# A change to a kernel

A Trainium2 kernel in Tile. Each change is traced through the code before it is run; then its result is given, and at the end why.

## The inputs

From the reference program:

~~~python
kernel_name = 'mk_adj_preln_d4_adj_64_1405c8'
~~~

The reference program's inputs, by name, type and shape:

~~~text
x: float32 [8, 2048, 64]
adj: float32 [2048, 2048]
L0_gnn_embedding: float32 [2048, 16]
L0_gnn_weight: float32 [16, 3, 64, 64]
L0_gnn_bias: float32 [16, 64]
L1_gnn_intervention_value: float32 [1, 64]
L1_gnn_W1: float32 [64, 128]
L1_gnn_b1: float32 [64]
L1_gnn_W2: float32 [64, 64]
L1_gnn_b2: float32 [64]
L2_gnn_w_nl: float32 [64, 2]
L2_gnn_b_nl: float32 [64]
L2_gnn_w_out: float32 [64, 64]
L2_gnn_b_out: float32 [64]
L3_gnn_a: float32 [128, 1]
~~~

## The kernel

This version passes the check below. Parts that the changes do not touch are left out, as marked.

~~~python
from contextlib import ExitStack, nullcontext
import concourse.bass as bass
import concourse.tile as tile
from concourse import mybir
from concourse.masks import make_identity
from concourse._compat import with_exitstack
F32 = mybir.dt.float32
F32R = mybir.dt.float32r
BF16 = mybir.dt.bfloat16
I32 = mybir.dt.int32
U8 = mybir.dt.uint8
AF = mybir.ActivationFunctionType
ALU = mybir.AluOpType
AX = mybir.AxisListType
EPS = 1e-5
ALPHA = 0.2
THRESHOLD = 0.5
INV_SQRT2 = 2.0 ** -0.5
KR, QE, CAP = 80.0, 50.0, 26.0
def kernel_body(tc: tile.TileContext, *args):
    nc = tc.nc
    with tc.tile_pool(name="flagp", bufs=1) as flagp:
        flag = flagp.tile([1, 1], I32, name="flag")
        uniform_path(tc, flag, *args)
        other = nc.values_load(flag[0:1, 0:1], min_val=0, max_val=1)
        with tc.If(other > 0):
            general_path(tc, *args)
@with_exitstack
def uniform_path(
# ... lines 30 to 36 left out
    bias: bass.AP,
    iv: bass.AP,
    w1: bass.AP,
    b1: bass.AP,
# ... lines 41 to 48 left out
):
    nc = tc.nc
    P = 128
    B, N, C = x.shape
    NP = B // 2
    NCH = N // P
    NB = N // 512
    D, K = weight.shape[0], weight.shape[1]
    DG = 512 // C
    G2 = 2 * NCH
    dram = ctx.enter_context(tc.tile_pool(name="dram", bufs=1, space=bass.MemoryType.DRAM))
    pro, prx = ExitStack(), ExitStack()
    psums = [pro.enter_context(tc.tile_pool(name="psump", bufs=1, space=bass.MemoryType.PSUM))]
    consts = ctx.enter_context(tc.tile_pool(name="consts", bufs=1))
    adjp = ctx.enter_context(tc.tile_pool(name="adjp", bufs=1))
    small = ctx.enter_context(tc.tile_pool(name="small", bufs=2))
    work = ctx.enter_context(tc.tile_pool(name="work", bufs=2))
    BT = adjp.tile([P, NCH, N], F32R, name="BT")
    xs = [dram.tile([P, NCH, 2 * C], F32, name=f"xs{p}") for p in range(NP)]
    hs = [dram.tile([P, NCH, 2 * C], F32, name=f"hs{p}") for p in range(NP)]
    crowD = dram.tile([1, N], F32, name="crowD")
    biasD = dram.tile([P, NCH, C], F32, name="biasD")
    t1D = dram.tile([P, N], F32, name="t1D")
    MD = dram.tile([N, N], BF16, name="MD")
    def bank(tag, name):
        return psums[-1].tile([P, 512], F32, tag=tag, name=name)
    def keep_warm(tag, times):
        warm = bank(tag, "warm")
        for _ in range(times):
            nc.tensor.matmul(warm[:, :P], ones, ones, start=True, stop=True)
    def block(tag, name, bufs):
        return work.tile([P, 4, 2 * C], F32, tag=tag, name=name, bufs=bufs)
    ident = consts.tile([P, P], F32, name="ident")
    nc.gpsimd.memset(ident, 0.0)
    order = [nc.gpsimd.affine_select(
        out=ident, in_=ident, compare_op=ALU.not_equal, fill=1.0, base=0,
        pattern=[[-1, P]], channel_multiplier=1,
    )]
    ones = consts.tile([P, P], F32, name="ones")
    nc.vector.memset(ones, 1.0)
    mhalf = consts.tile([P, 8], F32, name="mhalf")
    nc.gpsimd.memset(mhalf, -0.5)
    def part(nb):
        return slice(4 * nb, 4 * nb + 4)
    def rows_of(a, m):
        return a.rearrange("(b p t) n -> b t p n", p=P, t=4)[m // 4, m % 4]
    def runs_of(a, p, nb):
        return a[2 * p:2 * p + 2].rearrange("e (b p t) c -> b p e (t c)", p=P, t=4)[nb]
    def runs(acc):
        return acc.rearrange("p j f -> p (j f)").rearrange("p (e r) -> p e r", e=2)
    def nodes(acc):
        return acc.rearrange("p j f -> p (j f)").rearrange("p (e j c) -> p j e c", e=2, c=C)
    def load_x(layer, p, nb, queue=nc.sync):
        acc = block("acc", f"acc_{layer}_{p}_{nb}", 2)
        fill_x(acc, layer, p, nb, queue)
        return acc
    def fill_x(acc, layer, p, nb, queue=nc.sync):
        if layer == 0:
            return queue.dma_start(runs(acc), runs_of(x, p, nb))
        return queue.dma_start(acc, xs[p][:, part(nb), :])
    def load_h(p, nb, name, pool):
        t = pool.tile([P, 4, 2 * C], F32, tag="hb", name=f"hb_{name}", bufs=2 if lastp else 3)
        (nc.sync if lastp else nc.scalar).dma_start(t, hs[p][:, part(nb), :])
        return t
    def load_crow(nb, name, tag="crow"):
        t = work.tile([P, 512], F32, tag=tag, name=f"crow_{name}", bufs=2)
        nc.sync.dma_start(t, crowD[:, nb * 512:(nb + 1) * 512].to_broadcast([P, 512]))
        return t
    def groups(t):
        return t.rearrange("p j (b c) -> p (j b) c", b=2)
    def split(t):
        return t.rearrange("p j (b c) -> p j b c", b=2)
    def each(t):
        return t.rearrange("p (j b) -> p j b", b=2)
# ... lines 123 to 126 left out
    def norm_stages(xt, name, done, out_):
        z = block("z", f"z_{name}", 3)
        g = groups(z)
        mean = small.tile([P, 8], F32, name="mean")
        nc.vector.tensor_reduce(each(mean), nodes(xt), axis=AX.X, op=ALU.add)
        for e in range(2):
            firsts.append(nc.vector.scalar_tensor_tensor(
                split(z)[:, :, e], each(mean)[:, :, e, None].to_broadcast([P, 4, C]), -1.0 / C,
                nodes(xt)[:, :, e], op0=ALU.mult, op1=ALU.add
            ))
        sq = block("sq", f"sq_{name}", 1)
        squares.append(nc.scalar.activation(sq, z, AF.Square))
        yield
        var = small.tile([P, 8], F32, name="var", bufs=3)
        nc.vector.tensor_reduce(var, groups(sq), axis=AX.X, op=ALU.add)
        variances.append(
            nc.vector.tensor_scalar(var, var, 1.0 / C, EPS, op0=ALU.mult, op1=ALU.add)
        )
        rstd = small.tile([P, 8], F32, name="rstd", bufs=3)
        powers.append(nc.gpsimd.tensor_tensor(rstd, var, mhalf, op=ALU.pow))
        yield
        h = z if out_ is None else out_
        scales.append(nc.vector.scalar_tensor_tensor(
            groups(h), g, 0.0, rstd[:, :, None].to_broadcast([P, 8, C]), op0=ALU.max, op1=ALU.mult
        ))
        done(h)
        yield
    def norm_relu(xt, name, done, out_=None):
        n = norm_stages(xt, name, done, out_)
        next(n)
        pending.append([n, 2])
    def go_on():
        with tc.issue_after(ahead.pop().ins) if ahead else nullcontext():
            for e in list(pending):
                next(e[0])
                e[1] -= 1
                if e[1] == 0:
                    pending.remove(e)
        ahead.clear()
        if later:
            later.pop(0)()
    def all_done():
        while pending:
            go_on()
    copies = []
    lastp = []
    def halves(src, name, pool=None, later=None):
        pool, bufs = (work, 6) if pool is None else (pool, 4)
        Hq = pool.tile([P, 4, 2 * C], F32R, tag="H", name=f"H_{name}", bufs=bufs)
        Lq = pool.tile([P, 4, 2 * C], F32R, tag="L", name=f"L_{name}", bufs=bufs)
        Hv, Lv = (split(a) if len(src.shape) == 4 else a for a in (Hq, Lq))
        copies.append(nc.scalar.copy(Hv, src))
        def rest():
            lows.append(nc.vector.tensor_tensor(Lv, src, Hv.bitcast(F32), op=ALU.subtract))
        rest() if later is None else later.append(rest)
        return Hq, Lq
    def scaled(ps, out, crow):
        crow, to = (a.rearrange("p (t q) -> p t q", t=4) for a in (crow, out))
        ahead.append(nc.vector.tensor_tensor(
            to, ps.rearrange("p (q t) -> p t q", t=4), crow, op=ALU.mult
        ))
        products.append(ahead[-1])
        return out
    def product(hl, nb, name, out, crow, fill={}, tag="mm"):
        ps = bank(tag, f"bv_{name}")
        chunks(ps, hl, nb, range(NCH), fill)
        return scaled(ps, out, crow)
    def chunks(ps, hl, nb, ms, fill={}):
        for m in ms:
            for i in range(2):
                nc.tensor.matmul(
                    ps, hl[m // 4][i][:, m % 4, :], BT[:, m, nb * 512:(nb + 1) * 512],
                    start=(m == 0 and i == 0), stop=(m == NCH - 1 and i == 1),
                )
            if m in fill:
                fill[m]()
    def transposed(src, name):
        pt = psums[-1].tile([P, 4, P], F32, tag="tr", name=f"pt_{name}")
        for t in range(4):
            nc.tensor.transpose(pt[:, t, :], src(t), ident)
        return pt
    def to_feat(h, out, name):
        pt = transposed(lambda t: h[:, t, :], name)
        nc.scalar.copy(out, pt.rearrange("p t n -> p (t n)"))
        return out
    l0 = ExitStack()
    l0t = ctx.enter_context(tc.tile_pool(name="l0t", bufs=1))
    l0f = []
    def term(k, name):
        pool = l0t if k == 1 else l0f[0]
        return pool.tile([P, 512], F32, tag=f"t{k}", name=name, bufs=(2, 4, 1)[k])
    def norm_0(p, nb, also=None, xt=None):
        def done(z):
            if also is not None:
                also(z)
            stored.append(
                (nc.gpsimd if xt is None else nc.scalar).dma_start(hs[p][:, part(nb), :], z)
            )
        if xt is not None:
            return norm_stages(xt, f"0_{p}_{nb}", done, None)
        norm_relu(load_x(0, p, nb), f"0_{p}_{nb}", done)
    l0p = l0.enter_context(tc.tile_pool(name="l0p", bufs=1))
    wt = l0p.tile([P, K, D * C], F32, name="wt")
    prox = prx.enter_context(tc.tile_pool(name="prox", bufs=1))
    emb = consts.tile([P, NCH, D], F32, name="emb")
    norm_order = tuple((p, nb) for nb in range(NB) for p in range(2))
    x01, loads = [], []
    def load_x01(queue):
        p, nb = norm_order[len(x01)]
        nm = f"x_{p}_{nb}"
        if p == 1:
            t = term(1, nm).rearrange("p (j f) -> p j f", j=4)
        else:
            t = block("acc" if nb < 2 else "crow", nm, 2)
        loads.append(fill_x(t, 0, p, nb, queue))
        x01.append(t)
    def spare(tag, name):
        return work.tile([P, 512], F32, tag=tag, name=name, bufs=6)
    BTf = BT.bitcast(F32)
    cols = consts.tile([P, NCH, 1], F32, name="cols")
    def load_dg(q):
        loads.append(nc.gpsimd.dma_start(dg[q], bass.AP(
            tensor=adj.tensor, offset=adj.offset + 4 * q * (P * N + P),
            ap=[[N, P], [P * N + P, 4], [1, P]],
        )))
    def make_cols(q):
        for t in range(4):
            nc.vector.scalar_tensor_tensor(
                dg[q][:, t, :], dg[q][:, t, :], 1.0, ident,
                op0=ALU.mult, op1=ALU.mult, accum_out=cols[:, 4 * q + t, :],
            )
    def load_adj(m):
        loads.append(nc.gpsimd.dma_start(BT[:, m, :], rows_of(adj, m)))
    def load_wt(k):
        loads.append(nc.gpsimd.dma_start(
            wt[:C, k, :].rearrange("i (d o) -> i d o", d=D),
            weight[:, k].rearrange("d i o -> i d o"),
        ))
    def pool_loads(behind, what):
        order.append(behind)
        for f, i in what:
            with tc.issue_after(order[-1].ins):
                f(i)
            order.append(loads[-1])
    def behind_a(f, made):
        with tc.issue_after(chain_a[-1].ins) if chain_a else nullcontext():
            f()
        chain_a.append(made[-1])
    def sign(m):
        def half(hf):
            part_ = slice(hf * (N // 2), (hf + 1) * (N // 2))
            signs.append(nc.scalar.activation(BT[:, m, part_], BTf[:, m, part_], AF.Sign))
        for hf in range(2):
            behind_a(lambda: half(hf), signs)
    crows = []
    def make_crow(nb):
        pg = transposed(lambda t: cols[:, 4 * nb + t, :].to_broadcast([P, P]), f"c_{nb}")
        tag = "crow" if nb < 2 else "acc"
        crow = work.tile([P, 512], F32, tag=tag, name=f"crow_{nb}", bufs=2)
        nc.vector.tensor_copy(
            crow.rearrange("p (t q) -> p t q", t=4),
            pg.rearrange("p t n -> p (t n)").rearrange("p (q t) -> p t q", t=4),
        )
        nc.gpsimd.dma_start(crowD[:, nb * 512:(nb + 1) * 512], crow[0:1, :])
        crows.append(crow)
# ... lines 292 to 294 left out
    mask = prox.tile([P, 8, 1], F32, name="mask")
    bias8 = prox.tile([P, 1, C], F32, name="bias8")
    def load_emb(_):
        loads.append(nc.gpsimd.dma_start(
            emb.rearrange("p (b t) d -> p b (t d)", t=4),
            embedding.rearrange("(b p t) d -> p b (t d)", p=P, t=4),
        ))
    def load_bias(_):
        loads.append(nc.gpsimd.dma_start(bias8, bass.AP(
            tensor=bias.tensor, offset=bias.offset, ap=[[0, P // D], [C, D], [1, C]]
        )))
    def make_mask():
        nc.gpsimd.memset(mask, 1.0)
        for base, step, sign_ in ((0, -D, 1), (D - 1, D, -1)):
            last = nc.gpsimd.affine_select(
                out=mask[:, :, 0], in_=mask[:, :, 0], compare_op=ALU.is_ge, fill=0.0,
                base=base, pattern=[[step, 8]], channel_multiplier=sign_,
            )
        return last
    def turn_emb(last):
        pe = bank("tr", "pe")
        with tc.issue_after(last.ins):
            for g in range(2):
                nc.tensor.transpose(
                    pe[:, g * P:(g + 1) * P],
                    emb[:, 8 * g:8 * g + 8, :].rearrange("p j d -> p (j d)"), ident,
                )
        chain_v.append(nc.vector.tensor_copy(eT[:, :2 * P], pe[:, :2 * P]))
    def bias_products(last):
        for g in range(2):
            pb = bank("tr", f"pb_{g}")
            with tc.issue_after(last.ins):
                nc.tensor.matmul(pb, eT[:, g * P:(g + 1) * P], bd, start=True, stop=True)
            chain_v.append(nc.vector.tensor_copy(bnb[g], pb))
            nc.gpsimd.dma_start(
                biasD[:, 8 * g:8 * g + 8, :], bnb[g].rearrange("p (j c) -> p j c", c=C)
            )
    def back(src, p, nb):
        pt = transposed(lambda t: src[:, t * P:(t + 1) * P], f"t1_{p}_{nb}")
        return halves(pt, f"t1_{p}_{nb}")
    def term1(p, hl, behind):
        t1T, hl1 = [], []
        def go_back(nb):
            hl1.append(back(t1T[nb], p, nb))
        for nb in range(NB):
# ... lines 340 to 353 left out
    def behind_v(f):
        with tc.issue_after(chain_v[-1].ins) if chain_v else nullcontext():
            f()
    def low():
        behind_v(rests.pop(0))
        chain_v.append(lows[-1])
    norms = []
    def stage(k, i):
        p, nb = norm_order[k]
# ... lines 363 to 375 left out
    def norm_block(k):
        stage(k, 0)
        sign(2 * k - 2)
        sign(2 * k - 1)
        low()
        stage(k, 1)
        stage(k, 2)
    def step(p, m, banks):
        for i in range(2):
            for nb, ps in enumerate(banks):
                last = nc.tensor.matmul(
                    ps, hls[p][m // 4][i][:, m % 4, :], BT[:, m, nb * 512:(nb + 1) * 512],
                    start=(m == 0 and i == 0), stop=(m == NCH - 1 and i == 1),
                )
        return last
    banks = [[bank(f"b{4 * p + nb}", f"bv_{p}_{nb}a") for nb in range(4 - p)] for p in range(2)]
    keep_warm("tr", 34)
    for _ in range(2):
# ... lines 394 to 440 left out
            def columns():
                for q in range(NB):
                    make_cols(q)
# ... lines 444 to 455 left out
        wt_load = nc.sync.dma_start(wt[C:, k, :], wt[:C, k, :])
    t1T, hl1 = [], []
    for nb in range(NB):
        t1T.append(scaled(banks[0][nb], term(1, f"t1T_0_0_{nb}"), crows[nb]))
    def to_t1D(ps, nb):
        tx = work.tile([P, 512], F32, tag="z", name=f"t1T_0_1_{nb}a", bufs=3)
        scaled(ps, tx, crows[nb])
        nc.gpsimd.dma_start(t1D[:, nb * 512:(nb + 1) * 512], tx)
    def go_back(nb):
        hl1.append(back(t1T[nb], 0, nb))
    go_back(0)
    for nb in range(3):
        to_t1D(banks[1][nb], nb)
    h_first = spare("H", "h_first").rearrange("p (j f) -> p j f", j=4)
    nc.sync.dma_start(h_first, hs[0][:, part(0), :])
    nm = "0_1_3a"
    tx = work.tile([P, 512], F32, tag="z", name=f"t1T_{nm}", bufs=3)
# ... lines 473 to 488 left out
    l0f.append(l0.enter_context(tc.tile_pool(name="l0f", bufs=1)))
    l0q = l0.enter_context(tc.tile_pool(name="l0q", bufs=1))
    wD = dram.tile([P, 8, P], F32, name="wD")
    def fill_row(t, src):
        nc.sync.dma_start(
            t.rearrange("p (b c) -> p b c", b=2),
            bass.AP(tensor=src.tensor, offset=src.offset, ap=[[0, P], [0, 2], [1, C]]),
        )
    def col(src, width, name, t=None):
        t = consts.tile([P, width], F32, name=name) if t is None else t
        for hf in range(2):
            with tc.issue_after(wt_load.ins):
                nc.sync.dma_start(t[hf * C:(hf + 1) * C, :], src)
        return t
    b2r = l0q.tile([P, C], F32, name="b2r")
    with tc.issue_after(wt_load.ins):
        nc.sync.dma_start(b2r, b2[None, :].to_broadcast([P, C]))
    b1c = consts.tile([P, 1], F32, name="b1c")
    b1s = consts.tile([P, 1], F32, name="b1s")
    def make_weights():
        col(b1[:, None], 1, "b1c", b1c)
        b2c = col(b2[:, None], 1, "b2c")
        bnl = col(b_nl[:, None], 1, "bnl")
        wn = col(w_nl, 2, "wnl")
        ws = consts.tile([P, 1], F32, name="wsum")
        raw = block("z", "wz0", 3)
        nc.gpsimd.memset(raw, 0.0)
        for i, w in enumerate((w1[:, :C], w1[:, C:], w2, w_out)):
            for hf in range(2):
                hs_ = slice(hf * C, (hf + 1) * C)
                nc.sync.dma_start(raw[hs_, i, hs_], w)
        yield
        tr, pr = (block("z", f"wz{i}", 3) for i in (1, 2))
        nc.vector.tensor_copy(tr, transposed(lambda t: raw[:, t, :], "wT"))
        nc.vector.tensor_copy(w1e, tr[:, 1])
        ps = psums[-1].tile([P, 4, P], F32, tag="tr", name="wP")
        b2b, bnb = b2c.to_broadcast([P, P]), bnl.to_broadcast([P, P])
        pairs = ((raw[:, 2], tr[:, 0]), (raw[:, 2], tr[:, 1]), (b2b, tr[:, 1]), (bnb, tr[:, 3]))
        for i, (lhsT, rhs) in enumerate(pairs):
            nc.tensor.matmul(ps[:, i, :], lhsT, rhs, start=True, stop=True)
        nc.vector.tensor_copy(pr, ps)
        p1 = bank("tr", "wb1s")
        nc.tensor.matmul(p1[:, :1], tr[:, 0], b2c, start=True, stop=True)
        nc.vector.tensor_tensor(b1s, p1[:, :1], b1c, op=ALU.add)
        fill_row(raw[:, 0, :], b_out)
        nc.vector.tensor_tensor(pr[:, 3, :], pr[:, 3, :], raw[:, 0, :], op=ALU.add)
        with tc.issue_after(chain[-1].ins):
            nc.vector.tensor_scalar(wn, wn, INV_SQRT2, None, op0=ALU.mult)
            nc.vector.tensor_tensor(ws, wn[:, 0:1], wn[:, 1:2], op=ALU.add)
        nc.vector.tensor_scalar(tr[:, 3, :], tr[:, 3, :], ws, None, op0=ALU.mult)
        for hf in range(2):
            with tc.issue_after(wt_load.ins):
                nc.sync.dma_start(ivt[:, hf * C:(hf + 1) * C], iv)
        nc.gpsimd.dma_start(wD[:, 0:4], tr)
        nc.gpsimd.dma_start(wD[:, 4:8], pr)
        yield
    w1e = consts.tile([P, P], F32, name="w1e")
    ivt = consts.tile([1, P], F32, name="ivt")
    def feat(i, name):
        if i == 0:
            return term(1, name)
        return lastp[0].tile([P, 512], F32, tag="fm", name=name, bufs=4)
    two = (slice(0, C), slice(C, P))
    def back_two(fTs, wmat, name):
        ps = psums[-1].tile([P, 2, 512], F32, tag="big", name=f"bn_{name}")
        for i, fT in enumerate(fTs):
            for t in range(4):
                for hf in range(2):
                    for bb in range(2):
                        at = t * P + hf * C
                        nc.tensor.matmul(
                            ps[two[hf], bb, (4 * i + t) * C:(4 * i + t + 1) * C],
                            fT[two[bb], at:at + C], wmat[two[bb], two[bb]],
                            start=True, stop=True,
                        )
        return ps.rearrange("p b (t c) -> p t b c", c=C)
    def back_whole(fT, wmat, name):
        ps = bank("mm", f"bn_{name}").rearrange("p (t f) -> p t f", t=4)
        for t in range(4):
            nc.tensor.matmul(ps[:, t, :], fT[:, t * P:(t + 1) * P], wmat, start=True, stop=True)
        return ps
    items = [(1, p) for p in range(NP)] + [(2, p) for p in range(NP)]
    ops = {}
    relus = []
    def begin_next(n, q):
        if n >= len(items):
            return
        layer, p = items[n]
        nm = f"{layer}_{p}_{q}"
        hl, gT = ops.setdefault(n, ([], []))
        h = load_h(p, q, nm, lastp[0] if n else l0q)
        if layer == 2:
            hl.append(halves(h, nm))
            return
        if q == 0:
            with tc.issue_after(relus[-1].ins) if relus else nullcontext():
                nc.scalar.copy(h[0:1, 0, :], ivt)
        gT.append(to_feat(h, feat(0, f"gT_{nm}"), nm))
    def first_operand(q):
        begin_next(0, q)
        hl, gT = ops[0]
        hl.append(halves(back_whole(gT[q], w1e, f"u_{q}"), f"u_{q}"))
    def halve_two(n, q):
        if n < NP:
            hl, gT = ops[n]
            ps = back_two(gT[q:q + 2], w1e, f"u_{n}_{q}")
            for i in range(2):
                hl.append(halves(ps[:, 4 * i:4 * i + 4], f"u_{n}_{q + i}"))
    def rows4(r, times=4):
        return r.rearrange("p (b c) -> p b c", b=2)[:, None].to_broadcast([P, times, 2, C])
    def keep(p, nb, acc, name, more):
        norm_relu(acc, name, lambda z: nc.gpsimd.dma_start(hs[p][:, part(nb), :], z))
        nc.gpsimd.tensor_tensor(nodes(acc), nodes(acc), more, op=ALU.add)
        kept.append(nc.gpsimd.dma_start(xs[p][:, part(nb), :], acc))
    chain, kept = [], []
    def node_weights(p, nb, terms, between):
        acc = load_x(0, p, nb)
        bn = l0q.tile([P, 4, C], F32, name="bn", bufs=2)
        nc.sync.dma_start(bn, biasD[:, part(nb), :])
        odd = l0q.tile([P, 4, 2 * C], F32, name="odd")
        av, ov = nodes(acc), nodes(odd)
        for t in range(4):
            ts = slice(t * P, (t + 1) * P)
            for dg in range(D // DG):
                y = psums[-1].tile([P, 2, 512], F32, tag="big", name=f"y_{p}_{nb}_{t}_{dg}")
                for k in range(K):
                    for bb in range(2):
                        hs_ = slice(bb * C, (bb + 1) * C)
                        nc.tensor.matmul(
                            y[:, bb, :], terms[k][hs_, ts], wt[hs_, k, dg * 512:(dg + 1) * 512],
                            start=(k == 0), stop=(k == K - 1),
                        )
                for d in range(DG):
                    e = dg * DG + d
                    yd, ec = y[:, :, d * C:(d + 1) * C], emb[:, 4 * nb + t, e:e + 1]
                    xj = (av, ov)[d % 2][:, t]
                    old = xj if e != 1 else bn[:, t, None, :].to_broadcast([P, 2, C])
                    last = nc.vector.scalar_tensor_tensor(
                        xj, yd, ec, old, op0=ALU.mult, op1=ALU.add
                    )
            ahead.append(last)
            chain.append(last)
            go_on()
            between(nb, t)
        nc.vector.tensor_tensor(acc, acc, odd, op=ALU.add)
        keep(p, nb, acc, f"1_{p}_{nb}", b2r[:, None, None].to_broadcast([P, 4, 2, C]))
    def feat_0(p, q):
        h = h_first if p + q == 0 else load_h(p, q, f"f0_{p}_{q}", l0q)
        return to_feat(h, term(0, f"t0T_{p}_{q}"), f"0_{p}_{q}")
    first_t0 = []
    for p in range(NP):
        hl_next, t1T_next = [], []
        loaded = {}
        def load_next(q):
            nm = f"0_{p + 1}_{q}"
            if p == 0:
                loaded[q] = l0q.tile([P, 512], F32, tag="hb", name=f"t1b_{nm}", bufs=3)
                nc.scalar.dma_start(loaded[q], t1D[:, q * 512:(q + 1) * 512])
            elif p + 1 < NP:
                loaded[q] = load_h(p + 1, q, nm, l0q)
        def halve_next(q):
            if q in loaded:
                src = loaded.pop(q)
                with tc.issue_after(chain[-1].ins):
                    hl_next.append(
                        back(src, 1, q) if p == 0 else halves(src, f"0_{p + 1}_{q}")
                    )
        def between(nb, t):
            if 4 * p + nb + 1 == 4 * NP:
                first_operand(t)
            elif nb == 2 and t == 1:
                halve_next(0)
            elif nb == 3:
                halve_next(t + 1)
                if t == 0:
                    load_next(3)
        def reload_t1(q):
            t = term(1, f"t1T_0_1_{q}")
            nc.sync.dma_start(t, t1D[:, q * 512:(q + 1) * 512])
            t1T_next.append(t)
        if p > 1:
            steps = make_weights()
            def behind(nb):
                if p + 1 < NP:
                    norm_0(p + 1, nb)
                elif nb in (0, 2):
                    next(steps)
            t1T, hl1 = term1(p, hl, behind)
        for nb in range(NB):
            nm = f"0_{p}_{nb}b"
            crow = load_crow(nb, nm)
            t2T = product(
                hl1, nb, nm, term(2, f"t2T_{nm}"), crow,
                fill={12: lambda: first_t0.append(feat_0(0, 0))} if p + nb == 0 else {},
                tag="mm" if p + nb else "b6",
            )
            if p + nb == 0:
                t0T = first_t0[0]
            go_on()
            t0T_next = feat_0(*divmod(4 * p + nb + 1, 4)) if 4 * p + nb + 1 < 4 * NP else None
            if p + nb == 0:
                pro.close()
                psums.append(ctx.enter_context(
                    tc.tile_pool(name="psum", bufs=2, space=bass.MemoryType.PSUM)
                ))
            if nb == 3:
                load_next(2)
            node_weights(p, nb, (t0T, t1T[nb], t2T), between)
            t0T = t0T_next
            if nb in (1, 2):
                load_next(nb - 1)
            with tc.issue_after(kept[-1].ins):
                m = 4 * p + nb
                nc.gpsimd.dma_start(rows_of(MD, m), BTf[:, m, :])
# ... lines 703 to 707 left out
        else:
            hl = hl_next
    l0.close()
    lastw = ctx.enter_context(tc.tile_pool(name="lastw", bufs=1))
    wl = lastw.tile([P, 8, P], F32, name="wl")
    nc.sync.dma_start(wl, wD)
    w1vT, w1eT, w2T, wos, w1v2, w1e2, r1e, rbo = (wl[:, i, :] for i in range(8))
    lastp.append(ctx.enter_context(tc.tile_pool(name="lastp", bufs=1)))
    bad = lastp[0].tile([P, NCH, NB], F32, name="bad")
    tested = []
    def test_load():
        if len(tested) == NCH * NB:
            return
        i, q = divmod(len(tested), NB)
        rows, part_ = slice(i * P, (i + 1) * P), slice(q * 512, (q + 1) * 512)
        st = lastp[0].tile([P, 512], F32, name="st", bufs=3)
        nc.sync.dma_start(st, adj[rows, part_])
        mt = lastp[0].tile([P, 512], BF16, name="mt", bufs=3)
        nc.sync.dma_start(mt, MD[part_, rows], transpose=True)
        tested.append((st, mt))
    def test(k):
        i, q = divmod(k, NB)
        st, mt = tested[k]
        junk = lastp[0].tile([P, 512], U8, name="junk")
        nc.vector.scalar_tensor_tensor(
            junk, mt, cols[:, i, :], st, op0=ALU.mult, op1=ALU.not_equal,
            accum_out=bad[:, i, q:q + 1],
        )
        test_load()
    def test_end():
        for op, lim in ((ALU.is_gt, THRESHOLD), (ALU.is_lt, 0.0)):
            w = lastp[0].tile([P, NCH, 1], F32, name="w", bufs=2)
            nc.vector.tensor_scalar(w, cols, lim, None, op0=op)
            nc.vector.tensor_tensor(bad[:, :, 0:1], bad[:, :, 0:1], w, op=ALU.add)
        tot = lastp[0].tile([P, 1], F32, name="tot")
        nc.vector.tensor_reduce(tot, bad.rearrange("p i q -> p (i q)"), axis=AX.X, op=ALU.add)
        pf = bank("tr", "pf")
        nc.tensor.matmul(pf[:1, :1], tot, ones[:, :1], start=True, stop=True)
        nc.vector.tensor_scalar(flag, pf[:1, :1], 0.0, None, op0=ALU.is_gt)
    carry = []
    def step1(n, p, st, hl, gT):
        last = st == 2
        nm = f"1_{p}_{st}"
        g_new, hl_new, crow_of = [], [], {}
        def map_two(nb):
            ph = [bank("tr", f"ph_{nm}_{nb}_{bb}") for bb in range(2)]
            w = w1v2 if st else w1vT
            for i in range(2):
                for bb in range(2):
                    nc.tensor.matmul(
                        ph[bb][two[bb ^ i], :], w[two[bb], two[bb]], gT[nb + i][two[bb], :],
                        start=True, stop=True,
                    )
            for i in range(2):
                for bb in range(2):
                    nc.scalar.copy(gT[nb + i][two[bb], :], ph[bb][two[bb ^ i], :])
# ... lines 764 to 778 left out
        def sums_of(nb):
            crow_of[nb] = load_crow(nb, f"{nm}_{nb}")
            return bank("mm", f"bv_{nm}_{nb}")
        def scale(ps, nb):
            g_new.append(scaled(ps, feat((st + 1) % 2, f"g_{nm}_{nb}"), crow_of[nb]))
        def add(nb):
            g = g_new[nb]
            gadd = nc.vector.tensor_tensor(g, g, gT[nb], op=ALU.add)
            relus.append(nc.scalar.activation(g, g, AF.Relu, bias=b1s if st else b1c))
            if not last:
                k = 2 * (8 * p + 4 * st + nb)
                with tc.issue_after(gadd.ins):
                    test(k)
                    test(k + 1)
# ... lines 793 to 818 left out
        fill = {}
# ... lines 820 to 831 left out
    def layer1(n, p):
        hl, gT = ops[n]
        for st in range(3):
            hl, gT = step1(n, p, st, hl, gT)
        if n == NP - 1:
            begin_next(n + 1, 3)
    accs, es, zs, pS, totals = [], [], {}, {}, []
    sel = lastp[0].tile([P, P], F32, name="sel")
# ... lines 840 to 856 left out
    def sums(g):
        p, nb = divmod(g, NB)
# ... lines 859 to 867 left out
        if nb == NB - 1 or g + 2 == NP * NB:
            if not final:
                four = lastp[0].tile([P, 2 * C], F32, name="four")
                nc.vector.tensor_copy(four, pS[p][:, :2 * C])
                def total():
                    pS[p] = bank("tr", f"pS4_{p}")
                    nc.tensor.matmul(
                        pS[p][:, :2 * C], sel, four, start=True, stop=(nb == NB - 1)
                    )
                    if nb == NB - 1:
                        later.append(lambda: outputs(p))
# ... lines 879 to 888 left out
    def outputs(p):
        for nb in range(NB):
            acc = accs[NB * p + nb]
            for e in range(2):
                half = nodes(acc)[:, :, e]
                nc.vector.scalar_tensor_tensor(
                    half, pS[p][:, None, e * C:(e + 1) * C].to_broadcast([P, 4, C]), 1.0 / N, half,
                    op0=ALU.mult, op1=ALU.add
                )
            queue = nc.scalar if nb % 2 == 0 and p == NP - 1 else nc.sync
            queue.dma_start(runs_of(out, p, nb), runs(acc))
    def layer2(n, p):
        hl, _ = ops[n]
        def behind_all(q):
            with tc.issue_after(products[-1].ins), tc.issue_after(squares[-1].ins):
                begin_next(n + 1, q)
        def maps(g):
            if g == 0:
                return carry.pop()()
            for k in (g - 4, g - 3):
                if k >= 0:
                    sums(k)
            finish2(g - 2, 2)
        single = NP * NB - 4
        for nb in range(NB):
# ... lines 914 to 931 left out
            e = lastp[0].tile([P, 512], F32, tag="st", name=f"e_{nm}", bufs=3)
# ... lines 933 to 940 left out
    for _ in range(3):
        test_load()
    for n, (layer, p) in enumerate(items):
# ... lines 944 to 966 left out
):
    nc = tc.nc
    P = 128
    B, N, C = x.shape
    NP = B // 2
    NCH = N // P
    NB = N // 512
    D, K = weight.shape[0], weight.shape[1]
    DG = 512 // C
    G2 = 2 * NCH
    consts = ctx.enter_context(tc.tile_pool(name="g_consts", bufs=1))
    adjp = ctx.enter_context(tc.tile_pool(name="g_adjp", bufs=1))
    work = ctx.enter_context(tc.tile_pool(name="g_work", bufs=2))
    small = ctx.enter_context(tc.tile_pool(name="g_small", bufs=2))
    dram = ctx.enter_context(tc.tile_pool(name="g_dram", bufs=1, space=bass.MemoryType.DRAM))
    psum = ctx.enter_context(tc.tile_pool(name="g_psum", bufs=2, space=bass.MemoryType.PSUM))
    adjT = adjp.tile([P, NB, NCH, 512], F32, name="adjT")
    xs = [dram.tile([P, NCH, 2 * C], F32, name=f"g_xs{p}") for p in range(NP)]
    def node_tile(name):
        return work.tile([P, NCH, 2 * C], F32, tag="nm", name=name)
    def feat_tile(name):
        return work.tile([P, N], F32, tag="fm", name=name)
    def blk(tag, name, parts=P):
        return work.tile([parts, 512], F32, tag=tag, name=name)
    def bank(tag, name):
        return psum.tile([P, 512], F32, tag=tag, name=name)
    ident = consts.tile([P, P], F32, name="ident")
    make_identity(nc, ident)
    mhalf = consts.tile([P, G2], F32, name="mhalf")
    nc.vector.memset(mhalf, -0.5)
    qe_col = consts.tile([P, 1], F32, name="qe_col")
    nc.vector.memset(qe_col, QE)
    def load_x(layer, p):
        xt = work.tile([P, NCH, 2 * C], F32, tag="x", name=f"x_{layer}_{p}")
        if layer == 0:
            for bb in range(2):
                nc.sync.dma_start(
                    xt[:, :, bb * C:(bb + 1) * C], x[2 * p + bb].rearrange("(j p) c -> p j c", p=P)
                )
        else:
            nc.sync.dma_start(xt, xs[p])
        return xt
    def store_x(layer, p, xt):
        if layer < 3:
            nc.gpsimd.dma_start(xs[p], xt)
        else:
            for bb in range(2):
                nc.gpsimd.dma_start(
                    out[2 * p + bb].rearrange("(j p) c -> p j c", p=P), xt[:, :, bb * C:(bb + 1) * C]
                )
    def groups(t):
        return t.rearrange("p j (b c) -> p (j b) c", b=2)
    def spread(t, n):
        return t[:, :, None].to_broadcast([P, t.shape[1], n])
    def norm_relu(xt, name, pad=0):
        if pad:
            h = work.tile([P, NCH, 2, C + pad], F32, tag="nm", name=f"h_{name}")
            hg = h.rearrange("p j b c -> p (j b) c")[:, :, :C]
        else:
            h = node_tile(f"h_{name}")
            hg = groups(h)
        mean = small.tile([P, G2], F32, name="mean")
        nc.vector.tensor_reduce(mean, groups(xt), axis=AX.X, op=ALU.add)
        nc.vector.tensor_scalar(mean, mean, 1.0 / C, None, op0=ALU.mult)
        nc.vector.tensor_tensor(hg, groups(xt), spread(mean, C), op=ALU.subtract)
        var = small.tile([P, G2], F32, name="var")
        for q in range(4):
            sq = blk("blkb", f"sq_{name}_{q}")
            nc.scalar.activation(sq.rearrange("p (g c) -> p g c", c=C), hg[:, 8 * q:8 * q + 8, :], AF.Square)
            nc.vector.tensor_reduce(
                var[:, 8 * q:8 * q + 8], sq.rearrange("p (g c) -> p g c", c=C), axis=AX.X, op=ALU.add
            )
        nc.vector.tensor_scalar(var, var, 1.0 / C, EPS, op0=ALU.mult, op1=ALU.add)
        rstd = small.tile([P, G2], F32, name="rstd")
        nc.gpsimd.tensor_tensor(rstd, var, mhalf, op=ALU.pow)
        nc.vector.scalar_tensor_tensor(
            hg, hg, 0.0, spread(rstd, C), op0=ALU.max, op1=ALU.mult
        )
        return h
    def adj_mm(v, nb, name):
        ps = bank("mm", f"av_{name}_{nb}")
        for m in range(NCH):
            nc.tensor.matmul(ps, v[:, m, :], adjT[:, nb, m, :], start=(m == 0), stop=(m == NCH - 1))
        return ps
    def to_feat(v, name):
        vT = feat_tile(f"T_{name}")
        for nb in range(NB):
            ps = bank("tr", f"tf_{name}_{nb}")
            for t in range(4):
                nc.tensor.transpose(ps[:, t * P:(t + 1) * P], v[:, 4 * nb + t, :], ident)
            nc.scalar.copy(vT[:, nb * 512:(nb + 1) * 512], ps)
        return vT
    x_next = load_x(0, 0)
    l0 = ExitStack()
    l0p = l0.enter_context(tc.tile_pool(name="g_l0p", bufs=1))
    emb = l0p.tile([P, NCH, D], F32, name="emb")
    nc.sync.dma_start(emb, embedding.rearrange("(j p) d -> p j d", p=P))
    bias_t = l0p.tile([D, C], F32, name="bias_t")
# ... lines 1065 to 1081 left out
    wt = l0p.tile([P, K, D * C], F32, name="wt")
    for k in range(K):
        for hf in range(2):
# ... lines 1085 to 1090 left out
    bias_n = l0p.tile([P, NCH, C], F32, name="bias_n")
# ... lines 1092 to 1105 left out
    def two_halves(src, width, name, pool=None):
        t = (pool or consts).tile([P, width], F32, name=name)
        for hf in range(2):
            nc.sync.dma_start(t[hf * C:(hf + 1) * C, :], src)
        return t
    def row(src, reps, name, pool=None):
        t = (pool or consts).tile([P, reps, C], F32, name=name)
        nc.sync.dma_start(t, bass.AP(tensor=src.tensor, offset=src.offset, ap=[[0, P], [0, reps], [1, C]]))
        return t
    def block_diag_T(src, name, pool=None):
        st = blk("blka", f"st_{name}", C)
        for hf in range(2):
            nc.sync.dma_start(st[:, hf * C:(hf + 1) * C], src)
        ps = bank("tr", f"ps_{name}")
        nc.tensor.transpose(ps[:, :C], st[:, :P], ident[:C, :C])
        t = (pool or consts).tile([P, P], F32, name=name)
        nc.vector.memset(t, 0.0)
        for hf in range(2):
            s = slice(hf * C, (hf + 1) * C)
            nc.vector.tensor_copy(t[s, s], ps[s, :C])
        return t
    later = {}
    def load_later():
# ... lines 1129 to 1134 left out
        for hf in range(2):
            nc.sync.dma_start(w2n[hf * C:(hf + 1) * C, hf * C:(hf + 1) * C], w2)
        for name in ("w1v", "w1e"):
            ps = bank("tr", f"ps_{name}2")
            nc.tensor.matmul(ps[:, :P], w2n, later[name], start=True, stop=True)
            t = consts.tile([P, P], F32, name=f"{name}2")
# ... lines 1141 to 1146 left out
        later["r1e"] = consts.tile([P, P], F32, name="r1e")
# ... lines 1148 to 1151 left out
        later["b1s"] = consts.tile([P, 1], F32, name="b1s")
        nc.vector.tensor_tensor(later["b1s"], ps[:, :1], later["b1"], op=ALU.add)
        later["b2r"] = row(b2, 2, "b2r")
        ivt = consts.tile([1, 2 * C], F32, name="ivt")
        for hf in range(2):
            nc.sync.dma_start(ivt[:, hf * C:(hf + 1) * C], iv)
        later["iv"] = ivt
    def load_last(pool):
        later["wo"] = block_diag_T(w_out, "wod", pool)
        later["bnl"] = two_halves(b_nl[:, None], 1, "bnl", pool)
        later["bor"] = row(b_out, 2, "bor", pool)
        later["a1"] = row(a[:C, 0], 1, "a1r", pool)
        later["a2"] = row(a[C:, 0], 1, "a2r", pool)
        wn = two_halves(w_nl, 2, "wnl", pool)
        ws = pool.tile([P, 1], F32, name="wsum")
        nc.vector.tensor_scalar(wn, wn, INV_SQRT2, None, op0=ALU.mult)
        nc.vector.tensor_tensor(ws, wn[:, 0:1], wn[:, 1:2], op=ALU.add)
        later["wsum"] = ws
    def layer0(p, xt, h, hook):
        nm = f"0_{p}"
        t1T = feat_tile(f"t1T_{p}")
        t1 = node_tile(f"t1_{p}")
        for nb in range(NB):
# ... lines 1175 to 1186 left out
        t0T = to_feat(h, nm)
# ... lines 1188 to 1193 left out
        for nb in range(NB):
# ... lines 1195 to 1199 left out
            for t in range(4):
# ... lines 1201 to 1203 left out
                for dg in range(D // DG):
                    y = psum.tile([P, 2, 512], F32, tag="big", name=f"y_{p}_{j}_{dg}")
# ... lines 1206 to 1219 left out
    def back_to_nodes(fT, wmat, name):
        ps = psum.tile([P, 4, 2 * C], F32, tag="big", name=f"bn_{name}")
        for t in range(4):
            nc.tensor.matmul(ps[:, t, :], fT[:, t * P:(t + 1) * P], wmat, start=True, stop=True)
        return ps
    def add_row(xt, r):
        f = r.rearrange("p b c -> p (b c)")
        nc.vector.tensor_tensor(
            xt, xt, f[:, None, :].to_broadcast([P, NCH, 2 * C]), op=ALU.add
        )
# ... lines 1230 to 1232 left out
        gT = to_feat(v, f"1_{p}")
        u = node_tile(f"u_{p}")
        for nb in range(NB):
# ... lines 1236 to 1268 left out
    def layer2(p, xt, h, hook):
        add_row(xt, later["bor"])
        for nb in range(NB):
            ps = adj_mm(h, nb, f"2_{p}")
            if nb == 1:
                hook()
            gT = blk("blka", f"gT_{p}_{nb}")
            nc.scalar.activation(gT, ps, AF.Identity, bias=later["bnl"], scale=later["wsum"])
            pn = back_to_nodes(gT, later["wo"], f"2_{p}_{nb}")
            js = slice(4 * nb, 4 * nb + 4)
            nc.vector.tensor_tensor(xt[:, js, :], pn, xt[:, js, :], op=ALU.add)
    def make_mask():
        for nb in range(NB):
            for q in range(4):
                m = adjT[:, nb, 4 * q:4 * q + 4, :]
                nc.vector.tensor_scalar(m, m, THRESHOLD, None, op0=ALU.is_gt)
    def scores(p, h, l3p, ones):
        hg = h.rearrange("p j b c -> p (j b) c")[:, :, :C]
        s1 = l3p.tile([P, NCH, 2], F32, name="s1", bufs=1)
        s2 = l3p.tile([P, NCH, 2], F32, name="s2", bufs=1)
# ... lines 1289 to 1297 left out
        mx = l3p.tile([P, 2], F32, name="mx", bufs=1)
# ... lines 1299 to 1301 left out
        mx2 = l3p.tile([2, 1], F32, name="mx2", bufs=1)
# ... lines 1303 to 1305 left out
        S = l3p.tile([P, 2], F32, name="S", bufs=1)
# ... lines 1307 to 1310 left out
        G = l3p.tile([P, NCH, 2], F32, name="G")
        R = l3p.tile([P, NCH, 2], F32, name="R")
        E = l3p.tile([P, NCH, 2], F32, name="E")
# ... lines 1314 to 1321 left out
        hsum = l3p.tile([P, 2 * C], F32, name="hsum")
        nc.vector.tensor_copy(hsum, pS[:, :2 * C])
        Ef = E.rearrange("p j b -> p (j b)")
        nc.vector.tensor_tensor(hg, hg, spread(Ef, C), op=ALU.mult)
        nc.scalar.copy(h.rearrange("p j b c -> p (j b) c")[:, :, C:], Ef[:, :, None])
        return G, R, hsum
    def attention(p, xt, h, l3p, G, R, hsum, hook):
        nc.gpsimd.tensor_scalar(xt, xt, -1.0, None, op0=ALU.add)
        for bb in range(2):
            bs = slice(bb * C, (bb + 1) * C)
            for n2 in range(NB // 2):
                Grow = l3p.tile([P, 2, 512], F32, name="Grow")
# ... lines 1334 to 1341 left out
                acc = psum.tile([P, 2, 512], F32, tag="big", name=f"acc_{p}_{bb}_{n2}")
# ... lines 1343 to 1362 left out
    def finish_into(l3p):
        def finish(xt, acc, hsum, bs, nb, nm):
            oT = blk("blka", f"oT_{nm}", C + 1)
            nc.scalar.copy(oT, acc)
            po = psum.tile([P, 4, P], F32, tag="mm", name=f"po_{nm}")
# ... lines 1368 to 1371 left out
            o = l3p.tile([P, 4, C + 1], F32, name="o")
            nc.scalar.copy(o, po[:, :, :C + 1])
            none = l3p.tile([P, 4, 1], F32, name="none")
            rden = l3p.tile([P, 4, 1], F32, name="rden")
# ... lines 1376 to 1397 left out
    for n in range(4 * NP):
        layer, p = n // NP, n % NP
        if layer == 1 and p == 0:
            l0.close()
            load_last(ctx.enter_context(tc.tile_pool(name="g_lastp", bufs=1)))
        if layer == 3 and p == 0:
            l3p = l3.enter_context(tc.tile_pool(name="g_l3p", bufs=2))
            ones = l3p.tile([P, P], F32, name="ones", bufs=1)
# ... lines 1406 to 1409 left out
        xt, h, sc = nxt["x"], nxt["h"], nxt.get("sc")
        if n + 1 < 4 * NP:
            nxt["x"] = load_x((n + 1) // NP, (n + 1) % NP)
        def hook():
            m = n + 1
            if m < 4 * NP:
                h_m = norm_relu(nxt["x"], f"{m // NP}_{m % NP}", pad=1 if m // NP == 3 else 0)
                nxt["h"] = h_m
                nxt["sc"] = scores(m % NP, h_m, l3p, ones) if m // NP == 3 and m % NP else None
# ... lines 1419 to 1428 left out
_INS = [
# ... lines 1430 to 1433 left out
_OUTS = [((8, 2048, 64), "float32")]
def kernel(**inputs):
# ... lines 1436 to 1442 left out
    for name in _INS:
        a = _np.ascontiguousarray(inputs[name])
        arrays[f"in_{name}_dram"] = a
        args.append(nc.dram_tensor(f"in_{name}_dram", a.shape, _mybir.dt.from_np(a.dtype), kind="ExternalInput").ap())
    for i, (shape, dtype) in enumerate(_OUTS):
        dt = _mybir.dt.from_np(_np.dtype(dtype))
        args.append(nc.dram_tensor(f"out_{i}_dram", shape, dt, kind="ExternalOutput").ap())
# ... lines 1450 to 1455 left out
~~~

## The check

Each version is built for the chip and then run in the instruction-level simulator with its race detector on. The run must end, and the outputs must be finite and agree with the reference within bounds. A version can fail by a data race, a semaphore race, a deadlock, NaN or inf, wrong values, a read of memory that it has not written, or a refusal by the build. The simulator fills memory that was never written with NaN and refuses most reads of bytes that still belong to an earlier tile. Tile gives a tile its slot at its first write; tiles of one tag take their slots in the order in which the code first writes them, while other ready work may be reordered; a deadlock over slots is found when the kernel is built. The race detector takes semaphore waits and drains, with what follows from them, as order. Queue order serves between TensorE's matmuls and transposes, except in the row-tile case below; on another engine it does not order a compute instruction's write after an earlier compute instruction's read, whatever the distance. It also counts as data races, when nothing orders them, two engines on one PSUM bank and 32-partition quadrant, reads included; two matmuls from different row tiles of one tiling mode into one bank and quadrant; and two Pool instructions in which different Q7 cores both read or both write the same 16 partitions, the cores being counted from each operand's start partition. A wait on an engine's compute instruction covers its earlier compute instructions. Most reads of SBUF or PSUM bytes last written under another tensor's name are refused, padding included.

## Change 1, to the kernel above

~~~diff
--- before.py
+++ after.py
@@ -9,6 +9,7 @@
 BF16 = mybir.dt.bfloat16
 I32 = mybir.dt.int32
 U8 = mybir.dt.uint8
+U16 = mybir.dt.uint16
 AF = mybir.ActivationFunctionType
 ALU = mybir.AluOpType
 AX = mybir.AxisListType
@@ -70,6 +71,9 @@
     biasD = dram.tile([P, NCH, C], F32, name="biasD")
     t1D = dram.tile([P, N], F32, name="t1D")
     MD = dram.tile([N, N], BF16, name="MD")
+    hp = [[
+        dram.tile([NB, 2, P, 512], U16, name=f"hp{layer}_{p}") for p in range(NP)
+    ] for layer in range(2)]
     def bank(tag, name):
         return psums[-1].tile([P, 512], F32, tag=tag, name=name)
     def keep_warm(tag, times):
@@ -110,6 +114,30 @@
         t = pool.tile([P, 4, 2 * C], F32, tag="hb", name=f"hb_{name}", bufs=2 if lastp else 3)
         (nc.sync if lastp else nc.scalar).dma_start(t, hs[p][:, part(nb), :])
         return t
+    def bits(t):
+        return t.bitcast(U16)
+    def store_planes(h, layer, p, nb):
+        pl = bits(block("sq", f"pl_{layer}_{p}_{nb}", 1).rearrange("p t f -> p (t f)"))
+        hv = bits(h.rearrange("p t f -> p (t f)")).rearrange("p (q s) -> p s q", s=2)
+        pl = pl.rearrange("p (s q) -> p s q", s=2)
+        for s in range(2):
+            nc.scalar.copy(pl[:, s], hv[:, s])
+        nc.gpsimd.dma_start(hp[layer][p][nb].rearrange("s p q -> p s q"), pl)
+    def load_planes(layer, p, nb, pool):
+        t = pool.tile([P, 512], F32, tag="hb", name=f"pt_{layer}_{p}_{nb}", bufs=2 if lastp else 3)
+        pt = bits(t).rearrange("f (s n) -> f s n", s=2)
+        for s in range(2):
+            nc.sync.dma_start(
+                pt[:, s],
+                hp[layer][p][nb, s].rearrange("p (t f) -> (p t) f", t=4),
+                transpose=True,
+            )
+        return pt
+    def join_planes(pt, out):
+        ov = bits(out).rearrange("f (t n s) -> f s t n", t=4, s=2)
+        for s in range(2):
+            nc.scalar.copy(ov[:, s], pt[:, s].rearrange("f (n t) -> f t n", t=4))
+        return out
     def load_crow(nb, name, tag="crow"):
         t = work.tile([P, 512], F32, tag=tag, name=f"crow_{name}", bufs=2)
         nc.sync.dma_start(t, crowD[:, nb * 512:(nb + 1) * 512].to_broadcast([P, 512]))
@@ -222,6 +250,8 @@
             stored.append(
                 (nc.gpsimd if xt is None else nc.scalar).dma_start(hs[p][:, part(nb), :], z)
             )
+            if xt is None:
+                store_planes(z, 0, p, nb)
         if xt is not None:
             return norm_stages(xt, f"0_{p}_{nb}", done, None)
         norm_relu(load_x(0, p, nb), f"0_{p}_{nb}", done)
@@ -536,14 +566,12 @@
             nc.vector.tensor_scalar(wn, wn, INV_SQRT2, None, op0=ALU.mult)
             nc.vector.tensor_tensor(ws, wn[:, 0:1], wn[:, 1:2], op=ALU.add)
         nc.vector.tensor_scalar(tr[:, 3, :], tr[:, 3, :], ws, None, op0=ALU.mult)
-        for hf in range(2):
-            with tc.issue_after(wt_load.ins):
-                nc.sync.dma_start(ivt[:, hf * C:(hf + 1) * C], iv)
+        col(iv.rearrange("o c -> c o"), 1, "ivt", ivt)
         nc.gpsimd.dma_start(wD[:, 0:4], tr)
         nc.gpsimd.dma_start(wD[:, 4:8], pr)
         yield
     w1e = consts.tile([P, P], F32, name="w1e")
-    ivt = consts.tile([1, P], F32, name="ivt")
+    ivt = consts.tile([P, 1], F32, name="ivt")
     def feat(i, name):
         if i == 0:
             return term(1, name)
@@ -576,14 +604,14 @@
         layer, p = items[n]
         nm = f"{layer}_{p}_{q}"
         hl, gT = ops.setdefault(n, ([], []))
-        h = load_h(p, q, nm, lastp[0] if n else l0q)
         if layer == 2:
-            hl.append(halves(h, nm))
+            hl.append(halves(load_h(p, q, nm, lastp[0]), nm))
             return
+        pt = load_planes(1, p, q, lastp[0] if n else l0q)
+        with tc.issue_after(relus[-1].ins) if relus else nullcontext():
+            gT.append(join_planes(pt, feat(0, f"gT_{nm}")))
         if q == 0:
-            with tc.issue_after(relus[-1].ins) if relus else nullcontext():
-                nc.scalar.copy(h[0:1, 0, :], ivt)
-        gT.append(to_feat(h, feat(0, f"gT_{nm}"), nm))
+            nc.scalar.copy(gT[0][:, 0:1], ivt)
     def first_operand(q):
         begin_next(0, q)
         hl, gT = ops[0]
@@ -596,8 +624,10 @@
                 hl.append(halves(ps[:, 4 * i:4 * i + 4], f"u_{n}_{q + i}"))
     def rows4(r, times=4):
         return r.rearrange("p (b c) -> p b c", b=2)[:, None].to_broadcast([P, times, 2, C])
-    def keep(p, nb, acc, name, more):
-        norm_relu(acc, name, lambda z: nc.gpsimd.dma_start(hs[p][:, part(nb), :], z))
+    def store_h(z, p, nb):
+        nc.gpsimd.dma_start(hs[p][:, part(nb), :], z)
+    def keep(p, nb, acc, name, more, store=store_h):
+        norm_relu(acc, name, lambda z: store(z, p, nb))
         nc.gpsimd.tensor_tensor(nodes(acc), nodes(acc), more, op=ALU.add)
         kept.append(nc.gpsimd.dma_start(xs[p][:, part(nb), :], acc))
     chain, kept = [], []
@@ -631,11 +661,17 @@
             go_on()
             between(nb, t)
         nc.vector.tensor_tensor(acc, acc, odd, op=ALU.add)
-        keep(p, nb, acc, f"1_{p}_{nb}", b2r[:, None, None].to_broadcast([P, 4, 2, C]))
-    def feat_0(p, q):
-        h = h_first if p + q == 0 else load_h(p, q, f"f0_{p}_{q}", l0q)
-        return to_feat(h, term(0, f"t0T_{p}_{q}"), f"0_{p}_{q}")
-    first_t0 = []
+        keep(p, nb, acc, f"1_{p}_{nb}", b2r[:, None, None].to_broadcast([P, 4, 2, C]),
+             lambda z, p, nb: store_planes(z, 1, p, nb))
+    first_t0, restaged = [], []
+    def restage(times):
+        for _ in range(times):
+            p, q = divmod(len(restaged) + 1, NB)
+            if p > 1:
+                return
+            h = block("z", f"h_{p}_{q}", 3)
+            restaged.append(nc.sync.dma_start(h, hs[p][:, part(q), :]))
+            store_planes(h, 0, p, q)
     for p in range(NP):
         hl_next, t1T_next = [], []
         loaded = {}
@@ -654,6 +690,8 @@
                         back(src, 1, q) if p == 0 else halves(src, f"0_{p + 1}_{q}")
                     )
         def between(nb, t):
+            if t == 2 and ahead_t0:
+                join_planes(*ahead_t0)
             if 4 * p + nb + 1 == 4 * NP:
                 first_operand(t)
             elif nb == 2 and t == 1:
@@ -679,22 +717,29 @@
             crow = load_crow(nb, nm)
             t2T = product(
                 hl1, nb, nm, term(2, f"t2T_{nm}"), crow,
-                fill={12: lambda: first_t0.append(feat_0(0, 0))} if p + nb == 0 else {},
+                fill={12: lambda: first_t0.append(
+                    to_feat(h_first, term(0, "t0T_0_0"), "0_0_0")
+                )} if p + nb == 0 else {},
                 tag="mm" if p + nb else "b6",
             )
             if p + nb == 0:
                 t0T = first_t0[0]
             go_on()
-            t0T_next = feat_0(*divmod(4 * p + nb + 1, 4)) if 4 * p + nb + 1 < 4 * NP else None
+            ahead_t0 = []
             if p + nb == 0:
                 pro.close()
                 psums.append(ctx.enter_context(
                     tc.tile_pool(name="psum", bufs=2, space=bass.MemoryType.PSUM)
                 ))
+            if p == 0:
+                restage(2)
             if nb == 3:
                 load_next(2)
+            if 4 * p + nb + 1 < 4 * NP:
+                at = divmod(4 * p + nb + 1, NB)
+                ahead_t0 = [load_planes(0, *at, l0q), term(0, "t0T_%d_%d" % at)]
             node_weights(p, nb, (t0T, t1T[nb], t2T), between)
-            t0T = t0T_next
+            t0T = ahead_t0[-1] if ahead_t0 else None
             if nb in (1, 2):
                 load_next(nb - 1)
             with tc.issue_after(kept[-1].ins):
~~~

### Trace

1. Hunks in order.
- `U16` is a dtype name.
- `hp`: eight DRAM tiles `[4, 2, 128, 512]` U16, by layer and pair.
- `bits`, `store_planes` (tag `sq`, bufs 1), `load_planes` (tag `hb`, transposing sync DMA), `join_planes` (ACT copies).
- `norm_0`: adds a plane store when `xt is None`.
- `ivt` becomes `[P, 1]`, loaded through `col`.
- `begin_next`: layer 1 uses planes, and iv goes to column 0 of `gT[0]`.
- `keep` takes `store`; layer 0 passes the plane store, so layer-0 `keep` no longer writes `hs`.
- `feat_0` is removed; `restage` is added (tag `z`, bufs 3).
- `between` joins at t == 2; the loop preloads `ahead_t0` before `node_weights`.

2. Shapes in `store_planes`. `block` gives [128,4,128] F32, flat 512 words, 1024 halfwords under U16. `hv` splits "(q s)" so s=0 is the low half and s=1 the high half of word q; `pl` splits "(s q)", so each copy is [128,512] to [128,512]. The Trainium skill (ScalarE page) says the engine computes in FP32; every value 0..65535 is exact there, so bits survive, patterns that would be float NaNs included. The destination is SBUF, so the narrow-write rule of PSUM does not apply. The DMA goes to `hp[..][nb]` as "s p q -> p s q", [128,2,512] on both sides.

3. Transposing load. The source `hp[layer][p][nb, s]` is [128,512], seen as [(p t)=512, f=128], contiguous. The destination `pt[:, s]` is [128,512] halfwords at byte offset 0 or 1024. Legal? The Trainium skill's DMA page asks for HWDGE, an SBUF destination, a 2-byte dtype, 16-multiple partitions and 32-byte alignment. It names bf16 and fp16 where this is uint16; the width is what is moved, and MD's existing load has the same 512x128 shape on the same `nc.sync`. Two streams would corrupt, but every transpose here is on sync, and Tile serializes streams anyway.

4. Does `join_planes` put columns where `to_feat` did? `to_feat` wrote column t*128 + p. `pt` column is p*4 + t, viewed "(n t) -> t n"; `ov` is "(t n s)", so word t*128 + n, half s. Example: p=5, t=2 comes from halfword 22 and lands in word 261 = 2*128+5. Agreement. Each word gets both halves before any F32 reader, through the same tile, so the read is of written bytes under that tile's name.

5. Who writes `hp[0]` before each load? `restage` with `divmod(len(restaged) + 1, NB)`: p=0, nb=0 makes (0,1),(0,2), load (0,1). nb=1 makes (0,3),(1,0), load (0,2). nb=2 makes (1,1),(1,2), load (0,3). nb=3 makes (1,3), then index 8 gives p=2 and returns; load (1,0). At p=1 loads are (1,1),(1,2),(1,3),(2,0). Pair 3 is stored by `norm_0(p + 1, nb)` in `behind` at p=2, and (3,0) is loaded at p=2, nb=3. Pair 2's call is in unseen lines, but the printed `load_h(p + 1, q, ...)` at p=1, nb=1 already needs `hs[2]` part 0 stored before that, and the later (2,0) plane comes from the same `done` if called without `xt`. The load of (0,0) is never needed: `h_first` serves it. No missing writer is visible.

6. `hp[1]` and `hs`. Layer-0 `keep` writes `hp[1][p][nb]` in a `done` that runs two `go_on` later; `begin_next(0, q)` starts at p=3, nb=3 and reads pair 0, long stored. Layer 2 still uses `load_h`, and the default `store=store_h` keeps layer 1's stores in `hs`. `restage` reads `hs[0]` and `hs[1]`, which layer-0 `keep` no longer overwrites: no stale data.

7. iv. Node 0 was row p=0, t=0, hence feature column 0. `nc.scalar.copy(gT[0][:, 0:1], ivt)` follows the join in the code and overlaps it, so Tile orders the write after write. `iv` is [1,64]; "o c -> c o" gives [64,1] into each half of `ivt`, all 128 partitions written in `make_weights`, second step at p=3, nb=2 of `term1`, before `first_operand`.

8. Slots of `hb` in `l0q`, bufs 3. Worst at p=0, nb=3: loaded[1], loaded[2], then planes (1,0): three live. `load_next(3)` follows `halve_next(1)`, which frees loaded[1] through transposes that wait on neither of the others. Then join at t=2. Fits. Tag `t0`, bufs 2: the current t0T plus the next, first written at t=2; closes at two.

9. Slots of `z` (3) and `sq` (1) are the sharp question. `pl` of a pending norm comes after restage's `pl` in tag order. If three norms held all of `z` at `restage`, the h load would wait on a `done` whose `pl` waits behind restage's own: a cycle. Count: `keep` of nb-1 leaves one pending z; an unseen `norm_0(2, nb-1)` would add one. The `go_on` before `restage` advances both to their rstd stage, so two slots are held and their `sq` tiles already read. h of the first restage takes the third slot, its planes are copied and it frees; the second reuses it. At nb=0 the `tx` tiles of tag `z` are drained by DMAs. Only a second unseen norm per block would break this; pair 2 needs four norms over four trips, which gives no reason for one.

10. p=3: `make_weights` takes all three z tiles. The preceding `keep` frees z through `pl` copies and the DMA, none of which waits on those tiles.

11. Order edges. `issue_after(relus[-1].ins)` now covers every join. The relu is earlier in the code and waits on nothing the join makes, so this NoSync edge on ACT forms no cycle here. `hb` in `lastp` has 2 slots and each `pt` is read at once.

12. PSUM. `feat_0`'s `tr` use goes away; the pool swap at `pro.close()` loses a client, gaining none. No new SBUF tag exists and no tag gets a larger tile or more bufs, so space does not grow; `ivt` shrinks. No bank pairing is added: the new ACT copies are SBUF to SBUF.

13. Weighing. Layout, writers and slots close on the printed code. The riskiest new access is restage's `z` tile together with `pl` in single-slot `sq`, closed by the `go_on()` printed just before `restage(2)`, which leaves at most two pending by the visible count. Residual risk lies in the unseen norm calls and in uint16 on the transposing DMA and ACT. The forecast is a pass.

Verdict before the run: it passes the check (chance of passing: 73 in 100).

### Result

The version passed the check.

## Why change 1 passed

A near version deadlocked:

~~~text
DeadlockException: Deadlock detected!
Tile pl_0_0_3_1047 (needed by I-1048, InstTensorCopy from kernel.py::124) is waiting for a slot of tag 'z' of pool 'work' (bufs=3); all of that tag's slots are held by h_0_3_1045, z_0_2_0_991, z_1_0_0_977.
Tile acc_0_0_2_1286 (needed by I-1287, InstDMACopy from kernel.py::111) is waiting for a slot of tag 'acc' of pool 'work' (bufs=2); all of that tag's slots are held by acc_0_0_1_1061, acc_0_2_1_1214.
Tile bn_1758 (needed by I-1759, InstDMACopy from kernel.py::637) is waiting for a slot of tag 'bn' (without tag= or offset=, a tile's tag is its name) of pool 'l0q' (bufs=2); all of that tag's slots are held by bn_1288, bn_1518.
[cut]
~~~

From that version to this one:

~~~diff
--- before.py
+++ after.py
@@ -118,5 +118,5 @@
         return t.bitcast(U16)
     def store_planes(h, layer, p, nb):
-        pl = bits(block("z", f"pl_{layer}_{p}_{nb}", 3).rearrange("p t f -> p (t f)"))
+        pl = bits(block("sq", f"pl_{layer}_{p}_{nb}", 1).rearrange("p t f -> p (t f)"))
         hv = bits(h.rearrange("p t f -> p (t f)")).rearrange("p (q s) -> p s q", s=2)
         pl = pl.rearrange("p (s q) -> p s q", s=2)
@@ -129,6 +129,6 @@
         for s in range(2):
             nc.sync.dma_start(
-                pt[:, s].bitcast(BF16),
-                hp[layer][p][nb, s].rearrange("p (t f) -> (p t) f", t=4).bitcast(BF16),
+                pt[:, s],
+                hp[layer][p][nb, s].rearrange("p (t f) -> (p t) f", t=4),
                 transpose=True,
             )
~~~

The near version stops in `restage(2)` at p=0, nb=1. Its `h = block("z", f"h_{p}_{q}", 3)` takes the last of three `z` slots. The near version's message names the holders: h_0_3, z_0_2_0 and z_1_0_0, that is, the restaged tile and two norms still pending.

There `store_planes` also took `pl` from `z`, so pl_0_0_3 needed a fourth slot. h_0_3 is released only after the copies into that tile. The norms' `done` comes in a later `go_on`, and each `done` stores planes, so its own `z`-tagged `pl` queues behind. Nothing frees a slot. The `acc` and `bn` waits are likely consequences.

Here `pl = bits(block("sq", f"pl_{layer}_{p}_{nb}", 1)...` uses another tag. The `go_on()` before `restage` has issued the `var` reductions that read both norms' `sq` tiles, so its one slot comes free. `pl` drains through its DMA, h_0_3 is released, and the next h and later the norms' own planes follow in turn.

The check's text gives the first half of the rule, and the message fits the second: tiles of one tag are first written in code order, and a slot frees only when its holder's accesses, reads and writes, have finished. The near diff's bitcast lines have no part in the deadlock message.

The trace in hindsight. The forecast was right. Step 9 decided it: one `keep` norm, one `norm_0(2, nb-1)` and h fill `z`, exactly the three holders in the message, while `pl` sits in `sq`. It assumed the unprinted norm call; the message confirms it through z_0_2_0. Step 5's writer for pair 2's planes also rested on left-out lines.

Step 11 is false: "now covers every join". Only the join in `begin_next` stands under `issue_after(relus[-1].ins)`; `join_planes(*ahead_t0)` in `between` does not, and with `relus` empty there is no edge at all. Nothing follows from that. Step 12's "`feat_0`'s `tr` use goes away" is too broad: the fill's `to_feat(h_first, ...)` still transposes into tag `tr` of the old pool. That use was there before and does no harm.

The pass settles, for this build and simulator, the uint16 transposing loads and the slots of `z`, `sq` and `hb`. Uint16 transposes on a chip: not run.

To carry over. When a change adds a staging tile that copies out of a tile of a tag with few slots, count the tiles of that tag still pending there. If the staging tile shares the tag, check that a slot can free before it is written.
